# A change to a kernel

A Trainium2 kernel in raw Bass. Each change is traced through the code before it is run; then its result is given, and at the end why.

## The inputs

From the reference program:

~~~python
kernel_name = 'mk_decoder_preln_d1_seqx_r8_f31f26'
~~~

The reference program's inputs, by name, type and shape:

~~~text
x: float32 [16, 128, 128]
ctx_512: float32 [16, 128, 64]
L0_attn_A_log: float32 [128, 16]
L0_attn_D_param: float32 [128]
L0_attn_Wd: float32 [128, 128]
L0_attn_bd: float32 [128]
L0_attn_WB: float32 [128, 16]
L0_attn_bB: float32 [16]
L0_attn_WC: float32 [128, 16]
L0_attn_bC: float32 [16]
L0_attn_Wr: float32 [128, 4]
L0_attn_br: float32 [4]
L0_attn_up_w: float32 [4, 128, 512]
L0_attn_up_b: float32 [4, 512]
L0_attn_down_w: float32 [4, 512, 128]
L0_attn_down_b: float32 [4, 128]
L0_attn_ln_w: float32 [128]
L0_attn_ln_b: float32 [128]
L0_xattn_Wq: float32 [128, 128]
L0_xattn_bq: float32 [128]
L0_xattn_Wk: float32 [64, 128]
L0_xattn_bk: float32 [128]
L0_xattn_Wv: float32 [64, 128]
L0_xattn_bv: float32 [128]
L0_ffn_wg: float32 [128, 8]
L0_ffn_fc1_w: float32 [8, 512, 128]
L0_ffn_fc1_b: float32 [8, 512]
L0_ffn_fc2_w: float32 [8, 512, 128]
L0_ffn_fc2_b: float32 [8, 128]
L0_ffn_ln_gamma: float32 [128]
L0_ffn_ln_beta: float32 [128]
~~~

## The kernel

This version passes the check below. Parts that the changes do not touch are left out, as marked.

~~~python
from contextlib import ExitStack
import concourse.bass as bass
from concourse import mybir
ALU = mybir.AluOpType
ACT = mybir.ActivationFunctionType
AX = mybir.AxisListType
F32 = mybir.dt.float32
BF16 = mybir.dt.bfloat16
U32 = mybir.dt.uint32
I32 = mybir.dt.int32
P = 128
TILES = 16
GT = 4
PG = TILES // GT
GW = GT * P
SIZES = (4, 4, 4, 4)
G = len(SIZES)
START = [sum(SIZES[:g]) for g in range(G)]
TOKENS = TILES * P
NS = 16
UNITS = G * NS
CTXD = 64
E1 = 4
E2 = 8
FT = 4
HID = FT * P
NROW = 2 * NS + 1
CAP = 2 * int(1.25 * ((TOKENS + E2 - 1) // E2))
CT = CAP // P
SLOTS = E2 * CAP
LATE = SIZES[-1] * P
EARLY = CAP - LATE
EARLY_TOKENS = TOKENS - LATE
LT = LATE // P
# ... lines 35 to 37 left out
ROW = P + 1
# ... lines 39 to 42 left out
CLIP_H = 100.0
LOW = -3.0e38
# ... lines 45 to 55 stand in the diff
def mix_at(k, step):
    g, r = divmod(k - NS - 1 - step, NS)
    return g if r == 0 and 0 <= g < G else None
KV_SLOTS = [[NS * (g + 1) + r for r in (11, 12, 14)] for g in range(G - 2)]
KV_SLOTS += [[NS * (G - 1) + r for r in (3, 5, 6)], [NS * (G - 1) + r for r in (10, 14, 15)]]
def kv_at(k, step):
    at_step = [slots[step] for slots in KV_SLOTS]
    return at_step.index(k) if k in at_step else None
LATE_STEPS = {0: 0, 1: 0, 2: 1, 3: 1, 4: 2, 5: 3, 6: 4, 7: 5, 9: 6, 10: 6, 11: 7, 12: 8, 13: 9, 14: 10, 15: 11,
              16: 12, 17: 13, 18: 13, 19: 14, 20: 15, 21: 16, 22: 17}
LATE_PLACES = 20
def att_at(k, step):
    for g in range(G):
# ... lines 69 to 75 stand in the diff
    return range(0, START[2]) if g == 1 else tiles_of(g)
# ... lines 77 to 83 stand in the diff
    return G - 2 if k == FIRSTS_SLOT else next(
        (g for g in range(1, G) if g != G - 2 and att_at(k, 21) == g), None)
def firsts_at(k):
    found = []
    for g in range(1, G):
        first = next(s for s in range(NS * (G + 3)) if places_at(s) == g)
        for n, i in enumerate(counted(g)):
            if k == first + (n // 2 if g < G - 1 else 0):
# ... lines 92 to 100 stand in the diff
    with ExitStack() as st:
        def sb(name, shape, dt=F32):
            return st.enter_context(nc.sbuf_tensor(name, shape, dt))
        def sem(name):
            return st.enter_context(nc.semaphore(name))
# ... lines 106 to 111 left out
        yD = sb("yD", [P, TOKENS])
        acc = sb("acc", [P, TILES, P])
# ... lines 114 to 122 left out
        am = sb("am", [P, GT, P])
        a = sb("a", [P, A_RING, GT, P])
# ... lines 125 to 136 stand in the diff
        fc1raw = hid2[:].rearrange("p a b c -> p (a b c)")[:, 0:E2 * HID].rearrange(
# ... lines 138 to 143 stand in the diff
        yslot = sb("yslot", [P, 2, GW])
        first_y = yD[:, :].rearrange("p (i d) -> p i d", d=P)
        second_y = xT[:, :].rearrange("p (i d) -> p i d", d=P)
        blank = yslot[:].rearrange("p b n -> p (b n)")[:, 0:GT * ROW].rearrange("p (j n) -> p j n", n=ROW)
# ... lines 148 to 150 left out
        slot_no = sb("slot_no", [P, LT])
# ... lines 152 to 170 left out
        ident = sb("ident", [P, P])
        ident_bf = sb("ident_bf", [P, P], BF16)
        tri = sb("tri", [P, P], BF16)
        ones_bf = sb("ones_bf", [P, P], BF16)
        selid = sb("selid", [3 * NROW, NROW], BF16)
        iota8 = sb("iota8", [P, 8])
        nhalf = sb("nhalf", [P, TILES])
        vecs = sb("vecs", [NVEC, P])
        cols = sb("cols", [P, NVEC])
# ... lines 180 to 186 left out
        wv_sb = sb("wv_sb", [CTXD, P])
        wg_sb = sb("wg_sb", [P, E2])
# ... lines 189 to 195 stand in the diff
        vpe = sb("vpe", [P, TILES])
        nmr = sb("nmr", [P, TILES])
# ... lines 198 to 204 left out
        ix = sb("ix", [P, 2, TILES, 8], U32)
        ixf = sb("ixf", [P, 2, TILES, 8])
        dif = sb("dif", [P, 2, TILES, 10])
# ... lines 208 to 214 stand in the diff
        oh_bf = sb("oh_bf", [P, 2, TILES, 8], BF16)
        off = sb("off", [P, TILES + 1, 2, 8])
# ... lines 217 to 224 left out
        bank = [st.enter_context(nc.psum_tensor(f"bank{i}", [P, GW], F32)) for i in range(8)]
        C_BANK, MIX_BANK, DOWN_BANK, ATT_BANK = 1, 2, 5, 7
        PRE_BANK = MIX_BANK
        B_BANKS = (0, 3)
        UP_BANKS = (4, 6)
# ... lines 230 to 232 left out
        ld_moe1, ld_fc, ld_fb, ld_affine = sem("ld_moe1"), sem("ld_fc"), sem("ld_fb"), sem("ld_affine")
        dve_done = sem("dve_done")
# ... lines 235 to 251 left out
        a_done, B_ps, C_ps, y_started, summed = sem("a_done"), sem("B_ps"), sem("C_ps"), sem("y_started"), sem("summed")
        fcT_ps, fcT_done = sem("fcT_ps"), sem("fcT_done")
        ctxT_ps, ctxT_done = sem("ctxT_ps"), sem("ctxT_done")
# ... lines 255 to 261 stand in the diff
        zeroed, scattered = sem("zeroed"), sem("scattered")
# ... lines 263 to 267 left out
        y_sent = [sem(f"y_sent{k}") for k in range(2)]
# ... lines 269 to 275 stand in the diff
            return t[:, p * GW:(p + 1) * GW]
        def quads(p):
            return slice(p * GT, (p + 1) * GT)
        def width(g):
            return SIZES[g] * P
        def grp(t, g):
            return t[:, START[g] * P:START[g] * P + width(g)]
        def gsl(g):
            return slice(START[g], START[g] + SIZES[g])
# ... lines 285 to 298 left out
        def tiles3(t):
            return t.rearrange("p (j n) -> p j n", n=P)
        @block.vector
        def _(v):
            n = [0]
            def do(ins):
                ins.then_inc(dve_done, 1)
                n[0] += 1
                return n[0]
            def link(ins):
                v.wait_ge(dve_done, do(ins))
# ... lines 310 to 444 left out
            def one_hot(dst, sl, k, r):
                shape = [P, sl.stop - sl.start, 8]
                return v.tensor_tensor(dst, ixf[:, k, sl, r:r + 1].to_broadcast(shape),
                                       iota8[:].unsqueeze(1).to_broadcast(shape), ALU.is_equal)
            def route_first(g):
                v.wait_ge(lg_ps[0], g + 1)
                v.wait_ge(ld_w2, 16 * N_W2)
# ... lines 452 to 456 left out
            def inverse_sum(g, k):
                sl = csl(g) if k else gsl(g)
                v.wait_ge(ex_done[k], g if k else g + 1)
# ... lines 460 to 480 stand in the diff
                at["nmx", g] = n[0]
            def add_attention(g):
                v.wait_ge(p_done, g + 1)
                link(v.reciprocal(rps[:, gsl(g)], psums[:, gsl(g)]))
# ... lines 485 to 500 left out
            def choices(g):
                sl = csl(g)
                v.wait_ge(dve_done, at["ixf", 1, g])
# ... lines 504 to 519 left out
            def places(g):
# ... lines 521 to 523 left out
                cum = bank[count_bank(g)][:, 0:2 * ng * 8].rearrange("p (r i e) -> p r i e", r=2, i=ng)
                tot = bank[count_bank(g)][:, 2 * ng * 8:4 * ng * 8].rearrange("p (r i e) -> p r i e", r=2, i=ng)
# ... lines 526 to 585 left out
            def late_spots(g):
                sl = gsl(g)
                v.wait_ge(dve_done, n[0])
                for r, base in enumerate((from_low, from_top)):
                    do(v.tensor_tensor(ahead[:, sl, :] if r else loc[:, 0, sl, :], oh[:, r, sl, :],
                                       base[:].unsqueeze(1).to_broadcast([P, SIZES[g], 8]), ALU.mult))
                v.wait_ge(dve_done, n[0])
                for r, src in enumerate((loc[:, 0, sl, :], ahead[:, sl, :])):
# ... lines 594 to 602 stand in the diff
                if k == PRE0 + 1:
# ... lines 604 to 613 left out
                if (g := pre_at(k, 14)) is not None:
# ... lines 615 to 624 stand in the diff
                if (g := att_at(k, 3)) is not None:
                    ln_stats(x_tok, gsl(g), g, 2)
# ... lines 627 to 652 left out
                around(k)
# ... lines 654 to 659 stand in the diff
            drive(0)
# ... lines 661 to 703 left out
            def take_out(t):
                e, j = t // LT, t % LT
                v.wait_ge(dn2_ps, t + 1)
                if j == 0:
                    v.wait_ge(y_sent[e % 2], 16 * GT * (e // 2 + 1))
                do(v.tensor_tensor(yslot[:, e % 2, j * P:(j + 1) * P], bank[4 + t % 2][:, 0:P],
                                   fb_b[:, e, :], ALU.add))
                at["yslot", t] = n[0]
# ... lines 712 to 756 left out
        def _(sp):
            def load(dst, src, done):
                sp.dma_start(dst, src).then_inc(done, 16)
# ... lines 760 to 762 left out
            for dst, src in ((wd_sb[:], Wd), (Alog_sb[:], A_log), (wbc_sb[:, 0:NS], WB), (wbc_sb[:, NS:2 * NS], WC),
                             (bbc_b[:, 0:NS], everywhere(bB, NS)), (bbc_b[:, NS:2 * NS], everywhere(bC, NS))):
                load(dst, src, ld_w)
            for p in range(1, PG):
                load(x_tok[:, quads(p), :], x[quads(p)].rearrange("b t d -> t b d"), ld_x[p])
# ... lines 768 to 775 stand in the diff
            load(br_b[:], everywhere(br, E1), ld_w2)
            load(wq_sb[:], Wq, ld_w2)
            load(wk_sb[:], Wk, ld_w2)
            load(wv_sb[:], Wv, ld_w2)
            load(wg_sb[:], wg, ld_w2)
            load(ctx_tok[:], ctx.rearrange("b t d -> t b d"), ld_ctx)
            load(fc2[:], fc2_w.rearrange("e (t p) d -> p e t d", p=P), ld_fc)
            for q in range(QN):
# ... lines 784 to 794 stand in the diff
                    sp.wait_ge(dve_done, at["dest", e - 2])
                low = LATE0 + e * LATE
                sp.dma_start(xe_tok[:, e % 2, :, :], slots_in[low:low + LATE, :].rearrange(
                    "(j p) d -> p j d", p=P)).then_inc(ld_xe[e % 2], 16)
            for k in range(2):
                sp.wait_ge(y_sent[k], 16 * GT * (QN // 2))
# ... lines 801 to 804 left out
            for q in range(PG):
                sp.wait_ge(dve_done, at["out", q])
                sp.dma_start(out[quads(q)].rearrange("b t d -> t b d"), acc[:, quads(q), :]).then_inc(stored, 16)
            sp.wait_ge(stored, 16 * PG)
        @block.gpsimd
        def _(pool):
# ... lines 811 to 851 left out
            def inverse_root(sl, g, k):
# ... lines 853 to 861 left out
                pool.tensor_tensor(nmr[:, sl], nmr[:, sl], rstd[:, sl], ALU.mult).then_inc(rstd_done[k], 1)
# ... lines 863 to 877 left out
            def dispatch(r, i):
# ... lines 879 to 884 stand in the diff
                    pool.wait_ge(y_started, pre_of(g) + 1)
                else:
                    pool.wait_ge(summed, k)
                pool.wait_ge(dve_done, at["hc", k])
                pool.tensor_tensor(grp(yD, g), grp(yD, g), read_of(k), ALU.add).then_inc(summed, 1)
# ... lines 890 to 895 stand in the diff
                    inverse_root(slice(GT, TILES), 1, 0)
                if (g := pre_at(k, 5)) is not None and g:
                    split_rows(g)
                if (g := pre_at(k, 13)) is not None:
                    pool.wait_ge(normed[0], g + 1)
                    pool.wait_ge(ld_affine, 16 * N_AFFINE)
                    add_bias(quads(g), 1)
                if (g := pre_at(k, 7)) is not None:
                    pool.wait_ge(sp_ln, g + 1)
                    pool.wait_ge(relu_done, g + 1)
                    pool.tensor_tensor(quad(delta, g), quad(delta, g), z1[:], ALU.add).then_inc(delta_done, 1)
                if (g := pre_at(k, 8)) is not None:
                    pool.wait_ge(delta_done, g + 1)
                    pool.wait_ge(xT_done[0], g + 1)
                    pool.tensor_tensor(quad(u, g), quad(delta, g), quad(xT, g), ALU.mult).then_inc(u_done, 1)
                if (g := pre_at(k, 11)) is not None:
                    pool.wait_ge(dve_done, at["boundmax", g])
                    pool.wait_ge(absx_done, g + 1)
                    pool.tensor_tensor(z2[:], z2[:], absx[:], ALU.mult).then_inc(w_done, 1)
# ... lines 915 to 945 left out
            def send(half, j, to):
                pool.indirect_dma_start(y_rows[:], bass.IndirectOffsetOnAxis(ap=to, axis=0),
                                        yslot[:, half, j * P:(j + 1) * P], None, bounds_check=2 * TOKENS - 1,
                                        oob_is_err=False).then_inc(y_sent[half], 16)
# ... lines 950 to 963 left out
        def _(act):
            def load(dst, src, done):
                act.dma_start(dst, src).then_inc(done, 16)
# ... lines 967 to 970 left out
            act.wait_ge(ld_w, 16 * N_W)
            act.activation(Alog_sb[:], Alog_sb[:], ACT.Exp).then_inc(A_exp, 1)
            act.wait_ge(cols_ps, 1)
            act.activation(cols[:], bank[ATT_BANK][:, 0:NVEC], ACT.Copy).then_inc(cols_done, 1)
            act.wait_ge(cols_done, 1)
            act.wait_ge(const_done, N_CONST)
            def turn(k, g, dst, b):
                act.wait_ge(xT_ps[k], g + 1)
                act.activation(dst, bank[b][:, 0:dst.shape[-1]], ACT.Copy).then_inc(xT_done[k], 1)
# ... lines 980 to 993 left out
            def exp_scores(g, k):
# ... lines 995 to 1008 stand in the diff
                if (g := att_at(k, 1)) is not None:
                    normalize(1, g, gsl(g), acc, acc)
# ... lines 1011 to 1025 left out
                if (g := att_at(k, 10)) is not None:
                    act.wait_ge(dve_done, at["nmx", g])
                    for j, i in enumerate(tiles_of(g)):
                        act.activation(xn[:, i, :], bank[ATT_BANK][:, j * P:(j + 1) * P], ACT.Exp,
                                       bias=nmx[:, i:i + 1], accum_out=psums[:, i:i + 1]
                                       ).then_inc(p_done if j == SIZES[g] - 1 else p_step, 1)
# ... lines 1032 to 1037 left out
                if (g := pre_at(k, 4)) is not None:
# ... lines 1039 to 1041 left out
                    act.activation(z1[:], z0[:], ACT.Ln, bias=1.0).then_inc(sp_ln, 1)
# ... lines 1043 to 1048 left out
                if (g := pre_at(k, 3)) is not None:
# ... lines 1050 to 1052 left out
                    act.activation(z0[:], bank[MIX_BANK][:], ACT.Abs,
                                   bias=cols[:, C_BD:C_BD + 1]).then_inc(sp_exp, 1)
                    act.activation(quad(delta, g), bank[MIX_BANK][:], ACT.Relu,
                                   bias=cols[:, C_BD:C_BD + 1]).then_inc(relu_done, 1)
                if (g := pre_at(k, 7)) is not None:
                    act.wait_ge(rows_ps, g + 1)
                    if g >= 2:
                        act.wait_ge(summed, NS * (g - 1))
                    act.activation(rows[:, g % 2, :], bank[PRE_BANK][0:3 * NROW, 0:GW // 2].bitcast(BF16),
                                   ACT.Copy).then_inc(rows_done, 1)
                if (g := pre_at(k, 6)) is not None:
                    act.wait_ge(sp_ln, g + 1)
                    act.activation(absx[:], quad(xT, g), ACT.Abs).then_inc(absx_done, 1)
# ... lines 1066 to 1077 stand in the diff
                if (g := kv_at(k, 1)) is not None:
                    act.wait_ge(k_ps, g + 1)
                    if g == G - 1:
                        act.wait_ge(dve_done, at["bound", PG - 1])
                    act.activation(keys(g), bank[MIX_BANK][:, 0:width(g)], ACT.Identity,
                                   bias=cols[:, C_BK:C_BK + 1]).then_inc(k_done, 1)
                if (g := kv_at(k, 2)) is not None:
                    act.wait_ge(v_ps, g + 1)
                    act.activation(values(g), tiles3(bank[MIX_BANK][:, 0:width(g)]), ACT.Copy).then_inc(v_done, 1)
                if (g := att_at(k, 5)) is not None:
                    turn(1, g, grp(xT, g), ATT_BANK)
                if (g := att_at(k, 6)) is not None:
                    act.wait_ge(q_ps, g + 1)
                    act.activation(grp(yD, g), bank[ATT_BANK][:, 0:width(g)], ACT.Identity,
                                   bias=cols[:, C_BQ:C_BQ + 1]).then_inc(q_done, 1)
                if (g := att_at(k, 11)) is not None:
                    act.wait_ge(pT_ps, g + 1)
# ... lines 1095 to 1103 stand in the diff
                               ).then_inc(early_T, 1)
            for e in range(E2):
                for f in range(FT):
                    act.wait_ge(up1_ps, e + 1)
                    act.activation(hid1[:, e, f, :], bank[UP_BANKS[e % 2]][:, f * P:(f + 1) * P], ACT.Silu,
                                   bias=cols[:, C_FCB + e * FT + f:C_FCB + e * FT + f + 1]).then_inc(hid1_done, 1)
            def copy_expert(e):
                act.wait_ge(xeT_ps, e + 1)
                if e >= 2:
                    act.wait_ge(up2_ps, FT * (e - 1))
                act.activation(xeT[:, e % 2, :], bank[6 + e % 2][:], ACT.Copy).then_inc(xeT_done, 1)
# ... lines 1115 to 1121 left out
            for e in range(E2):
                for f in range(FT):
# ... lines 1124 to 1129 left out
                    act.activation(hid2[:, e % 2, f, 0:LATE], bank[m % 4][:],
                                   ACT.Silu, bias=cols[:, C_FCB + m:C_FCB + m + 1]).then_inc(hid2_done, 1)
# ... lines 1132 to 1142 left out
        def _(pe):
            pe.wait_ge(const_done, N_CONST)
            pe.wait_ge(ld_vec, 16 * N_VEC)
            pe.transpose(bank[ATT_BANK][:, 0:NVEC], vecs[:], ident[0:NVEC, 0:NVEC]).then_inc(cols_ps, 1)
            read = {MIX_BANK: None, C_BANK: (dve_done, at["hc", UNITS - 1]), ATT_BANK: (cols_done, 1)}
            def claim(b, reader):
                if read[b]:
                    pe.wait_ge(*read[b])
                read[b] = reader
                return bank[b]
# ... lines 1153 to 1166 left out
            def broadcast_row(b, row, g, done):
                p = pre_of(g)
                at_col = START[g] * P - p * GW
                pe.wait_ge(rows_done, p + 1)
# ... lines 1171 to 1191 stand in the diff
                    turn_xn(0, g, quads(g), PRE_BANK)
                if (g := pre_at(k, 3)) is not None:
                    o = claim(MIX_BANK, (relu_done, g + 1))
                    pe.wait_ge(ld_w, 16 * N_W)
# ... lines 1196 to 1218 left out
                if (g := pre_at(k, 13)) is not None:
                    o = claim(PRE_BANK, (dve_done, at["worst", g]))
                    pe.wait_ge(dve_done, at["bound", g])
                    pe.transpose(o[0:1, 0:P], bound[:, g:g + 1], ident[:]).then_inc(worst_ps, 1)
                if 0 <= (e := k - FC_SLOT) < E2:
                    o = claim(ATT_BANK, (fcT_done, e + 1))
                    pe.wait_ge(ld_fc, 16 * N_FC)
                    for f in range(FT):
                        ins = pe.transpose(o[:, f * P:(f + 1) * P], fc1raw[:, e, f, :], ident[:])
                    ins.then_inc(fcT_ps, 1)
                if k >= 0:
# ... lines 1230 to 1276 stand in the diff
                    if e % GT == 0:
# ... lines 1278 to 1282 left out
            def around_attention(k):
# ... lines 1284 to 1289 left out
                if (g := kv_at(k, 1)) is not None:
                    o = claim(MIX_BANK, (k_done, g + 1))
                    pe.matmul(o[:, 0:width(g)], wk_sb[:], ctxT[:, 0:width(g)], start=True, stop=True).then_inc(k_ps, 1)
# ... lines 1293 to 1300 left out
                if (g := att_at(k, 6)) is not None:
                    o = claim(ATT_BANK, (q_done, g + 1))
                    pe.matmul(o[:, 0:width(g)], wq_sb[:], grp(xT, g), start=True, stop=True).then_inc(q_ps, 1)
# ... lines 1304 to 1354 left out
            def early_down(e):
                pe.wait_ge(hid1_done, FT * (e + 1))
                if e == GT:
                    claim(MIX_BANK, None)
                for f in range(FT):
# ... lines 1360 to 1366 stand in the diff
                for f in range(FT):
                    if e >= 2 and f == 0:
                        pe.wait_ge(hid1_done, FT * (e - 1))
# ... lines 1370 to 1375 left out
            def turn_expert(e):
                pe.wait_ge(ld_xe[e % 2], 16 * (e // 2 + 1))
                if e == 0:
                    pe.wait_ge(hid1_done, FT * E2)
# ... lines 1380 to 1458 left out
~~~

## The check

Each version is built for the chip and then run in the instruction-level simulator with its race detector on. The run must end, and the outputs must be finite and agree with the reference within bounds. A version can fail by a data race, a semaphore race, a deadlock, NaN or inf, wrong values, a read of memory that it has not written, or a refusal by the build. The simulator fills memory that was never written with NaN and refuses most reads of bytes that still belong to an earlier tile.

## Change 1, to the kernel above

~~~diff
--- before.py
+++ after.py
@@ -45,11 +45,13 @@
 C_UPB, C_FCB, C_BD, C_D, C_BQ, C_BK = 0, 16, 48, 49, 50, 51
 NVEC = 52
 A_RING, A_BATCH, HC_RING, H_RING = 8, 4, 3, 3
+MT = GT + E1 - 1
+W_RING = 4
+SORTED = MT * P
+ATT_LAG = 25
 PRE0 = -NS
 def tiles_of(g):
     return range(START[g], START[g] + SIZES[g])
-def downs(g, e):
-    return 4 * START[g] + e * SIZES[g]
 def pre_at(k, step):
     p, r = divmod(k - PRE0 - step, NS)
     return p if r == 0 and 0 <= p < PG else None
@@ -69,7 +71,7 @@
         at_step = step if g < G - 2 else LATE_STEPS[step]
         if step >= 21 and g == G - 2:
             at_step = LATE_PLACES + step - 21
-        if k == NS * (g + 1) + 22 + at_step:
+        if k == NS * (g + 1) + ATT_LAG + at_step:
             return g
     return None
 def counted(g):
@@ -77,7 +79,7 @@
 def count_at(k, step):
     g = att_at(k, step)
     return None if g == 0 else g
-FIRSTS_SLOT = NS * G + 22
+FIRSTS_SLOT = NS * G + ATT_LAG
 SECONDS_SLOT = FIRSTS_SLOT + 1
 SECONDS_PARTS = {SECONDS_SLOT + 1: range(0, 2), SECONDS_SLOT + 3: range(2, 10), FIRSTS_SLOT + 9: range(10, 12)}
 def places_at(k):
@@ -92,9 +94,13 @@
                 found.append((g, i))
     return found
 FC_SLOT = 7
+TURN_STEP = 9
+UP_STEP = TURN_STEP + 1
+DOWN_STEP = UP_STEP + 1
+OUT_STEPS = (DOWN_STEP + GT, DOWN_STEP + MT)
 FIRST_SLOT = PRE0
-LAST_SLOT = NS * G + 22 + LATE_STEPS[22]
-EARLY_SLOT = NS * G + 22 + LATE_STEPS[20]
+LAST_SLOT = NS * G + ATT_LAG + LATE_STEPS[22]
+EARLY_SLOT = NS * G + ATT_LAG + LATE_STEPS[20]
 def decoder_layer(nc, x, ctx, A_log, D_param, Wd, bd, WB, bB, WC, bC, Wr, br, up_w, up_b, down_w,
                   down_b, ln_w, ln_b, Wq, bq, Wk, bk, Wv, bv, wg, fc1_w, fc1_b, fc2_w, fc2_b,
                   ln_gamma, ln_beta, out):
@@ -125,12 +131,35 @@
         by_gate = a[:].rearrange("p k j n -> p (k j) n")
         h = sb("h", [P, H_RING, GW])
         hc = sb("hc", [P, HC_RING, GW])
-        hid2 = sb("hid2", [P, 2, FT, CAP])
+        hid2 = sb("hid2", [P, 2, FT, LATE])
         hid = hid2[:, :, :, 0:GW]
         hid1 = hid2[:].rearrange("p a t n -> p (a t n)")[:, 0:E2 * FT * P].rearrange(
             "p (e t n) -> p e t n", e=E2, t=FT)
-        w1 = sb("w1", [P, E1, HID])
-        w2 = sb("w2", [P, E1, FT, P])
+        w1 = sb("w1", [P, W_RING, HID])
+        w2 = sb("w2", [P, W_RING, FT, P])
+        xsT = sb("xsT", [P, SORTED])
+        back = sb("back", [P, GT, P])
+        srt_in = [nc.dram_tensor(f"srt_in{g}", [SORTED, P], F32) for g in range(G)]
+        srt_out = [nc.dram_tensor(f"srt_out{g}", [SORTED, P], F32) for g in range(G)]
+        oh1 = sb("oh1", [P, GT, E1])
+        oh1_bf = sb("oh1_bf", [P, GT, E1], BF16)
+        rows128 = sb("rows128", [P, E1])
+        below = sb("below", [P, E1, E1])
+        count1 = sb("count1", [P, E1])
+        cmp1 = sb("cmp1", [P, E1, E1])
+        tiles1 = sb("tiles1", [P, E1])
+        first1 = sb("first1", [P, E1])
+        past1 = sb("past1", [P, E1])
+        off1 = sb("off1", [P, GT, E1])
+        loc1 = sb("loc1", [P, GT, E1])
+        spos = sb("spos", [P, GT])
+        sposu = sb("sposu", [P, TILES], U32)
+        whose = sb("whose", [P, MT, E1])
+        owner = sb("owner", [P, MT])
+        owner_no = sb("owner_no", [1, G, MT], I32)
+        owner_col = sb("owner_col", [8, 2, MT])
+        bias_of = sb("bias_of", [P, MT, FT, E1])
+        up_bias = sb("up_bias", [P, 2, MT, FT])
         fb_b = w1[:, 0:2, :].rearrange("p a (e d) -> p (a e) d", d=P)
         fc1T = sb("fc1T", [P, E2, HID])
         fc2 = sb("fc2", [P, E2, FT, P])
@@ -138,6 +167,8 @@
             "p (e t d) -> p e t d", e=E2, t=FT)
         xe_early = sb("xe_early", [P, E2, ROW])
         xe_tok = sb("xe_tok", [P, 2, LT, ROW])
+        xs_tok = xe_early[:].rearrange("p e n -> p (e n)")[:, 0:SORTED].rearrange("p (j d) -> p j d", d=P)
+        ys = xe_tok[:].rearrange("p b j n -> p (b j n)")[:, 0:SORTED].rearrange("p (j d) -> p j d", d=P)
         xe_flat = w2[:].rearrange("p e t d -> p (e t d)")
         xeT = xe_flat[:, 0:2 * LATE].rearrange("p (b n) -> p b n", b=2)
         xeT_early = xe_flat[:, 2 * LATE:2 * LATE + LATE0]
@@ -189,7 +220,6 @@
         bbc_b = sb("bbc_b", [P, 2 * NS])
         br_b = sb("br_b", [P, E1])
         bias1 = sb("bias1", [8, P])
-        gT = sb("gT", [8, GW])
         affine = sb("affine", [P, 5, P])
         stats = sb("stats", [P, TILES, 6])
         mv = sb("mv", [P, TILES, 2])
@@ -208,7 +238,6 @@
         ex = sb("ex", [P, 2, TILES, 10])
         zs = sb("zs", [P, 2, TILES])
         rz = sb("rz", [P, 2, TILES])
-        gate = sb("gate", [P, TILES, 8])
         g2 = sb("g2", [P, TILES, 2])
         den = sb("den", [P, TILES])
         oh = sb("oh", [P, 2, TILES, 8])
@@ -255,7 +284,11 @@
         k_ps, k_done, v_ps, v_done = sem("k_ps"), sem("k_done"), sem("v_ps"), sem("v_done")
         lg_ps = [sem(f"lg_ps{k}") for k in range(2)]
         ex_done = [sem(f"ex_done{k}") for k in range(2)]
-        gT_ps, gT_done, init_ps, init_done = sem("gT_ps"), sem("gT_done"), sem("init_ps"), sem("init_done")
+        yT_ps, yrow_done, cnt_ps = sem("yT_ps"), sem("yrow_done"), sem("cnt_ps")
+        cleared, sorted_in, ld_rows = sem("cleared"), sem("sorted_in"), sem("ld_rows")
+        xs_ps, xsT_done, evicted = sem("xs_ps"), sem("xsT_done"), sem("evicted")
+        st_rows, gathered = sem("st_rows"), sem("gathered")
+        ld_wt = [sem(f"ld_wt{r}") for r in range(W_RING)]
         up_ps, hid_done, dn_ps = sem("up_ps"), sem("hid_done"), sem("dn_ps")
         q_ps, q_done, sc_ps, p_step, p_done = sem("q_ps"), sem("q_done"), sem("sc_ps"), sem("p_step"), sem("p_done")
         pT_ps, pT_done, o_ps, cum_ps = sem("pT_ps"), sem("pT_done"), sem("o_ps"), sem("cum_ps")
@@ -269,7 +302,7 @@
         ld_y = [sem(f"ld_y{q}") for q in range(PG)]
         diag_done, sum_ps, stored = sem("diag_done"), sem("sum_ps"), sem("stored")
         block = st.enter_context(nc.Block())
-        N_W, N_W2, N_VEC, N_MOE1, N_FC, N_AFFINE = 6, 6, 6, 3, 2, 5
+        N_W, N_W2, N_VEC, N_MOE1, N_FC, N_AFFINE = 6, 6, 6, 1, 2, 5
         N_CONST = 13
         at = {}
         def quad(t, p):
@@ -460,21 +493,56 @@
                 v.wait_ge(dve_done, at["ixf", k, g])
                 link(v.tensor_reduce(zs[:, k, sl], ex[:, k, sl, 0:8], AX.X, ALU.add))
                 link(v.reciprocal(rz[:, k, sl], zs[:, k, sl]))
-            def gate_first(g):
+            def choose_expert(g):
+                v.wait_ge(dve_done, at["ixf", 0, g])
+                link(v.tensor_tensor(oh1[:], ixf[:, 0, gsl(g), 0:1].to_broadcast([P, GT, E1]),
+                                     iota8[:, 0:E1].unsqueeze(1).to_broadcast([P, GT, E1]), ALU.is_equal))
+                do(v.tensor_copy(oh1_bf[:], oh1[:]))
+                at["oh1", g] = n[0]
+            def sort_places(g):
                 sl = gsl(g)
-                inverse_sum(g, 0)
-                link(one_hot(gate[:, sl, :], sl, 0, 0))
-                do(v.tensor_tensor(gate[:, sl, :], gate[:, sl, :],
-                                   rz[:, 0, sl].unsqueeze(2).to_broadcast([P, SIZES[g], 8]), ALU.mult))
-                at["gate", g] = n[0]
-            def add_expert(g, e):
-                v.wait_ge(dn_ps, downs(g, e + 1))
-                v.wait_ge(init_done, g + 1)
-                v.wait_ge(dve_done, at["acc", g, e - 1] if e else at["gate", g])
+                square = [P, E1, E1]
+                v.wait_ge(cnt_ps, g + 1)
+                cum = bank[MIX_BANK][:, 0:GT * E1].rearrange("p (i e) -> p i e", e=E1)
+                tot = bank[MIX_BANK][:, GT * E1:2 * GT * E1].rearrange("p (i e) -> p i e", e=E1)
+                link(v.tensor_reduce(count1[:], tot.rearrange("p i e -> p e i"), AX.X, ALU.add))
+                link(v.tensor_tensor(cmp1[:], count1[:].unsqueeze(2).to_broadcast(square),
+                                     rows128[:].unsqueeze(1).to_broadcast(square), ALU.is_gt))
+                link(v.tensor_reduce(tiles1[:], cmp1[:], AX.X, ALU.add))
+                link(v.tensor_tensor(cmp1[:], below[:], tiles1[:].unsqueeze(1).to_broadcast(square), ALU.mult))
+                link(v.tensor_reduce(first1[:], cmp1[:], AX.X, ALU.add))
+                link(v.tensor_scalar(off1[:, 0, :], first1[:], float(P), -1.0, ALU.mult, ALU.add))
+                for j in range(GT - 1):
+                    link(v.tensor_tensor(off1[:, j + 1, :], off1[:, j, :], tot[:, j, :], ALU.add))
+                link(v.tensor_tensor(loc1[:], off1[:], cum, ALU.add))
+                at["cnt", g] = n[0]
+                link(v.tensor_tensor(loc1[:], loc1[:], oh1[:], ALU.mult))
+                link(v.tensor_reduce(spos[:], loc1[:], AX.X, ALU.add))
+                link(v.tensor_copy(sposu[:, sl], spos[:]))
+                at["spos", g] = n[0]
+            def sort_owners(g):
+                wide = [P, MT, E1]
+                link(v.tensor_tensor(past1[:], first1[:], tiles1[:], ALU.add))
+                link(v.tensor_tensor(whose[:], iota8[:, 0:MT].unsqueeze(2).to_broadcast(wide),
+                                     past1[:].unsqueeze(1).to_broadcast(wide), ALU.is_ge))
+                link(v.tensor_reduce(owner[:], whose[:], AX.X, ALU.add))
+                link(v.tensor_scalar_min(owner[:], owner[:], float(E1 - 1)))
+                link(v.tensor_copy(owner_no[:, g, :], owner[0:1, :]))
+                at["owner", g] = n[0]
+                do(v.tensor_scalar(owner_col[:, g % 2, :], owner[0:8, :], slot_no[0:8, 0:1], None, ALU.is_equal))
+                link(v.tensor_tensor(whose[:], owner[:].unsqueeze(2).to_broadcast(wide),
+                                     iota8[:, 0:E1].unsqueeze(1).to_broadcast(wide), ALU.is_equal))
+                link(v.tensor_tensor(bias_of[:], whose[:].unsqueeze(2).to_broadcast([P, MT, FT, E1]),
+                                     cols[:, C_UPB:C_UPB + E1 * FT].rearrange("p (e f) -> p f e", f=FT)
+                                     .unsqueeze(1).to_broadcast([P, MT, FT, E1]), ALU.mult))
+                link(v.tensor_reduce(up_bias[:, g % 2, :, :], bias_of[:], AX.X, ALU.add))
+                at["up_bias", g] = n[0]
+            def add_expert(g):
+                v.wait_ge(gathered, 16 * GT * (g + 1))
                 for j, i in enumerate(tiles_of(g)):
-                    do(v.scalar_tensor_tensor(acc[:, i, :], bank[DOWN_BANK][:, j * P:(j + 1) * P],
-                                              gate[:, i, e:e + 1], acc[:, i, :], ALU.mult, ALU.add))
-                at["acc", g, e] = n[0]
+                    do(v.scalar_tensor_tensor(acc[:, i, :], back[:, j, :], rz[:, 0, i:i + 1], acc[:, i, :],
+                                              ALU.mult, ALU.add))
+                at["acc", g] = n[0]
             def row_max(g):
                 v.wait_ge(sc_ps, g + 1)
                 do(v.tensor_reduce(nmx[:, gsl(g)], tiles3(bank[ATT_BANK][:, 0:width(g)]), AX.X, ALU.max, negate=True))
@@ -594,9 +662,8 @@
                     do(v.tensor_reduce(spot[:, r, sl], src, AX.X, ALU.add))
                 v.wait_ge(dve_done, n[0])
             def around(k):
-                for e in range(E1):
-                    if (g := mix_at(k, 4 * e + 9)) is not None:
-                        add_expert(g, e)
+                if (g := mix_at(k, ATT_LAG - 2)) is not None:
+                    add_expert(g)
                 if k == PRE0:
                     v.wait_ge(ld_x[0], 16)
                     ln_stats(x_tok, quads(0), 0, 0)
@@ -615,10 +682,14 @@
                     decide(g)
                 if (g := mix_at(k, 1)) is not None:
                     route_first(g)
+                if (g := mix_at(k, 2)) is not None:
+                    choose_expert(g)
                 if (g := mix_at(k, 4)) is not None:
-                    gate_first(g)
+                    sort_places(g)
+                    sort_owners(g)
+                    inverse_sum(g, 0)
                 if (g := att_at(k, 0)) is not None:
-                    v.wait_ge(dve_done, at["acc", g, E1 - 1])
+                    v.wait_ge(dve_done, at["acc", g])
                     ln_stats(acc, gsl(g), g, 1)
                 if (g := att_at(k, 2)) is not None:
                     add_normed(g)
@@ -654,6 +725,9 @@
             link(v.memset(lg[:], LOW))
             link(v.memset(off[:, 0, :, :], 0.0))
             v.wait_ge(const_done, N_CONST)
+            link(v.tensor_scalar_mul(rows128[:], iota8[:, 0:E1], float(P)))
+            link(v.tensor_tensor(below[:], iota8[:, 0:E1].unsqueeze(1).to_broadcast([P, E1, E1]),
+                                 iota8[:, 0:E1].unsqueeze(2).to_broadcast([P, E1, E1]), ALU.is_lt))
             link(v.tensor_scalar(home[:], iota8[:], float(LATE), float(LATE0), ALU.mult, ALU.add))
             for k in range(FIRST_SLOT, 0):
                 slot(k)
@@ -768,8 +842,6 @@
             for k, t in enumerate((ln_w, ln_b, ln_gamma, ln_beta, bv)):
                 load(affine[:, k, :], everywhere(t, P), ld_affine)
             load(fc1raw, fc1_w.rearrange("e (t p) d -> p e t d", p=P), ld_fc)
-            load(w1[:], up_w.rearrange("e d f -> d e f"), ld_moe1)
-            load(w2[:], down_w.rearrange("e (t p) d -> p e t d", p=P), ld_moe1)
             sp.wait_ge(const_done, N_CONST)
             load(bias1[0:E1, :], down_b, ld_moe1)
             load(wr_sb[:], Wr, ld_w2)
@@ -784,11 +856,35 @@
                 load(slots_in[q * GW:(q + 1) * GW, :].rearrange("(p r) d -> p r d", p=P), blank, zeroed)
             for q in range(2 * PG):
                 load(y_rows[q * GW:(q + 1) * GW, :].rearrange("(p r) d -> p r d", p=P), blank[:, :, 0:P], zeroed)
-            sp.wait_ge(up_ps, G * E1 * FT)
+            for g in range(G):
+                load(srt_in[g][0:GW, :].rearrange("(p r) d -> p r d", p=P), blank[:, :, 0:P], cleared)
+                load(srt_in[g][GW:SORTED, :].rearrange("(p r) d -> p r d", p=P), blank[:, 0:E1 - 1, 0:P], cleared)
+            def weights(g, j, e):
+                t = g * MT + j
+                r = t % W_RING
+                if t >= W_RING:
+                    sp.wait_ge(dn_ps, t - W_RING + 1)
+                load(w1[:, r, :], up_w[bass.ds(e, 1), :, :].rearrange("e d f -> d (e f)"), ld_wt[r])
+                load(w2[:, r, :, :], down_w[bass.ds(e, 1), :, :].rearrange("e (t p) d -> p (e t) d", p=P), ld_wt[r])
+            for g in range(G):
+                sp.wait_ge(dve_done, at["owner", g])
+                for j in range(MT):
+                    if j == W_RING:
+                        sp.wait_ge(sorted_in, 16 * GT * (g + 1))
+                        if g:
+                            sp.wait_ge(xs_ps, g)
+                        load(xs_tok, srt_in[g][:].rearrange("(j p) d -> p j d", p=P), ld_rows)
+                    weights(g, j, sp.value_load(owner_no[0:1, g, j:j + 1], min_val=0, max_val=E1 - 1))
+                for half, (lo, hi) in enumerate(((0, GT), (GT, MT))):
+                    sp.wait_ge(evicted, 2 * g + half + 1)
+                    load(srt_out[g][lo * P:hi * P, :].rearrange("(j p) d -> p j d", p=P), ys[:, lo:hi, :], st_rows)
+            sp.wait_ge(up_ps, G * MT)
             sp.dma_start(fb_b, fc2_b.rearrange("(o e) d -> o e d", o=1).broadcast_to([P, E2, P])).then_inc(ld_fb, 16)
             sp.wait_ge(scattered, 16 * 2 * START[G - 1])
+            sp.wait_ge(xs_ps, G)
             sp.dma_start(xe_early[:], slots_in[0:LATE0, :].rearrange("(e p) d -> p e d", p=P)).then_inc(ld_early, 16)
             sp.wait_ge(scattered, 16 * 2 * TILES)
+            sp.wait_ge(st_rows, 16 * 2 * G)
             for e in range(E2):
                 if e >= 2:
                     sp.wait_ge(xeT_ps, e - 1)
@@ -879,6 +975,23 @@
                 pool.indirect_dma_start(slots_in[:], bass.IndirectOffsetOnAxis(ap=posu[:, r, i:i + 1], axis=0),
                                         xrow[:, i, :], None, bounds_check=SLOTS - 1,
                                         oob_is_err=False).then_inc(scattered, 16)
+            def sort_rows(g):
+                if g == 0:
+                    pool.wait_ge(cleared, 16 * 2 * G)
+                pool.wait_ge(yrow_done, g + 1)
+                pool.wait_ge(dve_done, at["spos", g])
+                for i in tiles_of(g):
+                    pool.indirect_dma_start(srt_in[g][:], bass.IndirectOffsetOnAxis(ap=sposu[:, i:i + 1], axis=0),
+                                            acc[:, i, :], None, bounds_check=SORTED - 1,
+                                            oob_is_err=False).then_inc(sorted_in, 16)
+            def fetch_rows(g):
+                pool.wait_ge(st_rows, 16 * 2 * (g + 1))
+                if g:
+                    pool.wait_ge(dve_done, at["acc", g - 1])
+                for j, i in enumerate(tiles_of(g)):
+                    pool.indirect_dma_start(back[:, j, :], None, srt_out[g][:],
+                                            bass.IndirectOffsetOnAxis(ap=sposu[:, i:i + 1], axis=0),
+                                            bounds_check=SORTED - 1, oob_is_err=False).then_inc(gathered, 16)
             def add_state(k):
                 g = k // NS
                 if k % NS == 0:
@@ -890,6 +1003,10 @@
             for k in range(FIRST_SLOT, LAST_SLOT + 1):
                 if 0 <= k - 1 < UNITS:
                     add_state(k - 1)
+                if (g := mix_at(k, OUT_STEPS[1] + 1)) is not None:
+                    fetch_rows(g)
+                if (g := mix_at(k, 5)) is not None:
+                    sort_rows(g)
                 if k == PRE0:
                     inverse_root(quads(0), 0, 0)
                 if k == PRE0 + 1:
@@ -995,14 +1112,24 @@
                 sl = csl(g) if k else gsl(g)
                 act.wait_ge(dve_done, at["dif", k, g])
                 act.activation(ex[:, k, sl, :], dif[:, k, sl, :], ACT.Exp).then_inc(ex_done[k], 1)
-            def silu(g, i):
-                e, f = i // FT, i % FT
-                m = g * E1 + e
-                act.wait_ge(up_ps, m * FT + f + 1)
-                if f == 0 and m >= 2:
-                    act.wait_ge(dn_ps, downs((m - 2) // E1, (m - 2) % E1 + 1))
-                act.activation(hid[:, m % 2, f, 0:width(g)], bank[UP_BANKS[f % 2]][:, 0:width(g)], ACT.Silu,
-                               bias=cols[:, C_UPB + i:C_UPB + i + 1]).then_inc(hid_done, 1)
+            def silu(g, j):
+                t = g * MT + j
+                act.wait_ge(up_ps, t + 1)
+                if j == 0:
+                    act.wait_ge(dve_done, at["up_bias", g])
+                if t >= 2:
+                    act.wait_ge(dn_ps, t - 1)
+                for f in range(FT):
+                    ins = act.activation(hid[:, t % 2, f, 0:P], bank[UP_BANKS[t % 2]][:, f * P:(f + 1) * P], ACT.Silu,
+                                         bias=up_bias[:, g % 2, j, f:f + 1])
+                ins.then_inc(hid_done, 1)
+            def take_out(g, half):
+                lo, hi = (0, GT) if half == 0 else (GT, MT)
+                act.wait_ge(dn_ps, g * MT + hi)
+                if g:
+                    act.wait_ge(st_rows, 16 * 2 * g)
+                act.activation(ys[:, lo:hi, :], tiles3(bank[DOWN_BANK][:, 0:(hi - lo) * P]), ACT.Copy
+                               ).then_inc(evicted, 1)
             for k in range(FIRST_SLOT, LAST_SLOT + 1):
                 if (g := pre_at(k, 1)) is not None:
                     normalize(0, g, quads(g), xn, x_tok)
@@ -1066,12 +1193,14 @@
                 if 0 <= (e := k - FC_SLOT) < E2:
                     act.wait_ge(fcT_ps, e + 1)
                     act.activation(fc1T[:, e, :], bank[ATT_BANK][:], ACT.Copy).then_inc(fcT_done, 1)
-                if (g := mix_at(k, 6)) is not None:
-                    act.wait_ge(gT_ps, g + 1)
-                    act.activation(gT[:, 0:width(g)], bank[MIX_BANK][0:8, 0:width(g)], ACT.Copy).then_inc(gT_done, 1)
-                if (g := mix_at(k, 8)) is not None:
-                    act.wait_ge(init_ps, g + 1)
-                    act.activation(acc[:, gsl(g), :], tiles3(bank[MIX_BANK][:, 0:width(g)]), ACT.Copy).then_inc(init_done, 1)
+                if (g := mix_at(k, 0)) is not None:
+                    act.wait_ge(yT_ps, g + 1)
+                    act.activation(acc[:, gsl(g), :], tiles3(bank[DOWN_BANK][:]), ACT.Copy).then_inc(yrow_done, 1)
+                if (g := mix_at(k, TURN_STEP)) is not None:
+                    act.wait_ge(xs_ps, g + 1)
+                    for half, (lo, hi) in enumerate(((0, GT), (GT, MT))):
+                        act.activation(xsT[:, lo * P:hi * P], bank[UP_BANKS[half]][:, 0:(hi - lo) * P], ACT.Copy
+                                       ).then_inc(xsT_done, 1)
                 if (g := kv_at(k, 0)) is not None:
                     act.wait_ge(ctxT_ps, g + 1)
                     act.activation(ctxT[:, 0:width(g)], bank[MIX_BANK][0:CTXD, 0:width(g)], ACT.Copy).then_inc(ctxT_done, 1)
@@ -1095,9 +1224,12 @@
                     act.activation(grp(xT, g), bank[ATT_BANK][:, 0:width(g)], ACT.Copy).then_inc(pT_done, 1)
                 if (g := att_at(k, 15)) is not None:
                     turn(2, g, grp(xT, g), ATT_BANK)
-                for i in range(E1 * FT):
-                    if (g := mix_at(k, i)) is not None:
-                        silu(g, i)
+                for j in range(MT):
+                    if (g := mix_at(k, UP_STEP + j)) is not None:
+                        silu(g, j)
+                for half in range(2):
+                    if (g := mix_at(k, OUT_STEPS[half])) is not None:
+                        take_out(g, half)
             for h2 in range(EQ):
                 act.wait_ge(early_ps, h2 + 1)
                 act.activation(xeT_early[:, h2 * GW:(h2 + 1) * GW], bank[B_BANKS[h2]][:], ACT.Copy
@@ -1171,21 +1303,30 @@
                 pe.matmul(bank[b][:, 0:width(g)], selid[:, row:row + 1].to_broadcast([3 * NROW, P]),
                           rows[:, p % 2, at_col:at_col + width(g)],
                           start=True, stop=True).then_inc(done, 1)
-            def up(g, i):
-                e, f = i // FT, i % FT
-                m = (g * E1 + e) * FT + f
-                if m >= 2:
-                    pe.wait_ge(hid_done, m - 1)
-                pe.matmul(bank[UP_BANKS[f % 2]][:, 0:width(g)], w1[:, e, f * P:(f + 1) * P], grp(yD, g),
-                          start=True, stop=True).then_inc(up_ps, 1)
-            def down(g, e, j):
-                m = g * E1 + e
-                pe.wait_ge(hid_done, (m + 1) * FT)
-                if j == 0 and m:
-                    pe.wait_ge(dve_done, at["acc", (m - 1) // E1, (m - 1) % E1])
+            def up(g, j):
+                t = g * MT + j
+                b = bank[UP_BANKS[t % 2]]
+                pe.wait_ge(xsT_done, 2 * (g + 1))
+                pe.wait_ge(ld_wt[t % W_RING], 32 * (t // W_RING + 1))
+                if t >= 2:
+                    pe.wait_ge(hid_done, t - 1)
                 for f in range(FT):
-                    ins = pe.matmul(bank[DOWN_BANK][:, j * P:(j + 1) * P], hid[:, m % 2, f, j * P:(j + 1) * P],
-                                    w2[:, e, f, :], start=(f == 0), stop=(f == FT - 1))
+                    ins = pe.matmul(b[:, f * P:(f + 1) * P], w1[:, t % W_RING, f * P:(f + 1) * P],
+                                    xsT[:, j * P:(j + 1) * P], start=True, stop=True)
+                ins.then_inc(up_ps, 1)
+            def down(g, j):
+                t = g * MT + j
+                o = bank[DOWN_BANK][:, j % GT * P:(j % GT + 1) * P]
+                pe.wait_ge(hid_done, t + 1)
+                if j == 0:
+                    pe.wait_ge(yrow_done, g + 1)
+                if j == GT:
+                    pe.wait_ge(evicted, 2 * g + 1)
+                pe.matmul(o, owner_col[0:E1, g % 2, j:j + 1].to_broadcast([E1, P]), bias1[0:E1, :],
+                          start=True, stop=False)
+                for f in range(FT):
+                    ins = pe.matmul(o, hid[:, t % 2, f, 0:P], w2[:, t % W_RING, f, :],
+                                    start=False, stop=(f == FT - 1))
                 ins.then_inc(dn_ps, 1)
             def around(k):
                 if (g := pre_at(k, 2)) is not None:
@@ -1230,47 +1371,44 @@
                     around_attention(k)
                     around_mixture(k)
             def next_up(k):
-                for i in range(E1 * FT):
-                    if (g := mix_at(k, i)) is not None:
-                        if i == 0:
-                            pe.wait_ge(ld_moe1, 16 * N_MOE1)
-                            pe.wait_ge(summed, NS * (g + 1))
-                        up(g, i)
+                for j in range(MT):
+                    if (g := mix_at(k, UP_STEP + j)) is not None:
+                        up(g, j)
             def around_mixture(k):
                 if (g := mix_at(k, 0)) is not None:
                     o = claim(MIX_BANK, (dve_done, at["lg", 0, g]))
                     pe.wait_ge(ld_w2, 16 * N_W2)
-                    for j in range(SIZES[g]):
-                        i = START[g] + j
-                        if j == 0:
-                            pe.wait_ge(summed, NS * (g + 1))
+                    pe.wait_ge(summed, NS * (g + 1))
+                    for j, i in enumerate(tiles_of(g)):
                         ins = pe.matmul(o[:, j * E1:(j + 1) * E1], yD[:, i * P:(i + 1) * P], wr_sb[:],
                                         start=True, stop=True)
                     ins.then_inc(lg_ps[0], 1)
-                if (g := mix_at(k, 6)) is not None:
-                    o = claim(MIX_BANK, (gT_done, g + 1))
-                    pe.wait_ge(dve_done, at["gate", g])
-                    for j in range(SIZES[g]):
-                        ins = pe.transpose(o[0:8, j * P:(j + 1) * P], gate[:, START[g] + j, :], ident[:])
-                    ins.then_inc(gT_ps, 1)
-                for half in range(2):
-                    if (g := mix_at(k, 7 + half)) is None:
-                        continue
-                    o = bank[MIX_BANK] if half else claim(MIX_BANK, (init_done, g + 1))
-                    if half == 0:
-                        pe.wait_ge(gT_done, g + 1)
-                    for j in range(half * SIZES[g] // 2, (half + 1) * SIZES[g] // 2):
-                        i = START[g] + j
-                        pe.matmul(o[:, j * P:(j + 1) * P], yD[:, i * P:(i + 1) * P], ident[:],
-                                  start=True, stop=False)
-                        ins = pe.matmul(o[:, j * P:(j + 1) * P], gT[:, j * P:(j + 1) * P], bias1[:],
-                                        start=False, stop=True)
-                    if half:
-                        ins.then_inc(init_ps, 1)
-                for e in range(E1):
-                    for j in range(GT):
-                        if (g := mix_at(k, 4 * e + 5 + j)) is not None and j < SIZES[g]:
-                            down(g, e, j)
+                    if g:
+                        pe.wait_ge(evicted, 2 * g)
+                    for j, i in enumerate(tiles_of(g)):
+                        ins = pe.transpose(bank[DOWN_BANK][:, j * P:(j + 1) * P], yD[:, i * P:(i + 1) * P], ident[:])
+                    ins.then_inc(yT_ps, 1)
+                if (g := mix_at(k, 3)) is not None:
+                    o = claim(MIX_BANK, (dve_done, at["cnt", g]))
+                    pe.wait_ge(dve_done, at["oh1", g])
+                    pe.matmul(o[:, 0:GT * E1], tri[:], oh1_bf[:].rearrange("p i e -> p (i e)"), start=True, stop=True)
+                    pe.matmul(o[:, GT * E1:2 * GT * E1], ones_bf[:], oh1_bf[:].rearrange("p i e -> p (i e)"),
+                              start=True, stop=True).then_inc(cnt_ps, 1)
+                if (g := mix_at(k, TURN_STEP)) is not None:
+                    pe.wait_ge(ld_rows, 16 * (g + 1))
+                    if g:
+                        pe.wait_ge(hid_done, MT * g)
+                    else:
+                        pe.wait_ge(ld_moe1, 16 * N_MOE1)
+                    for j in range(MT):
+                        ins = pe.transpose(bank[UP_BANKS[j // GT]][:, j % GT * P:(j % GT + 1) * P],
+                                           xs_tok[:, j, :], ident[:])
+                    ins.then_inc(xs_ps, 1)
+                for j in range(MT):
+                    if (g := mix_at(k, DOWN_STEP + j)) is not None:
+                        if j == 0:
+                            pe.wait_ge(dve_done, at["up_bias", g])
+                        down(g, j)
             def turn_early():
                 pe.wait_ge(ld_early, 16)
                 for e in range(E2):
@@ -1360,7 +1498,7 @@
                     ins = pe.matmul(bank[EARLY_BANKS[e // GT]][:, e % GT * P:(e % GT + 1) * P], hid1[:, e, f, :],
                                     fc2[:, e, f, :], start=(f == 0), stop=(f == FT - 1))
                 ins.then_inc(dn1_ps, 1)
-            pe.wait_ge(dve_done, at["acc", G - 1, E1 - 1])
+            pe.wait_ge(dve_done, at["acc", G - 1])
             for e in range(E2):
                 if e % GT == 0:
                     pe.wait_ge(early_T, e // GT + 1)
~~~

### Trace

1. The diff, hunk by hunk.
 - Constants: MT = 7, W_RING = 4, SORTED = 896, ATT_LAG = 25; `downs` goes.
 - `att_at`, FIRSTS_SLOT, LAST_SLOT and EARLY_SLOT move from lag 22 to 25.
 - TURN_STEP = 9, UP_STEP = 10, DOWN_STEP = 11, OUT_STEPS = (15, 18).
 - Buffers: `hid2` shrinks; `w1`/`w2` become a 4-slot ring; `xsT`, `back`, the sort scratch, `owner*` and `up_bias` arrive with DRAM `srt_in`/`srt_out`; `xs_tok` aliases `xe_early`, `ys` aliases `xe_tok`; `gT` and `gate` go.
 - Semaphores: gT/init ones are replaced by yT_ps, yrow_done, cnt_ps, cleared, sorted_in, ld_rows, xs_ps, xsT_done, evicted, st_rows, gathered, ld_wt[4]. N_MOE1 becomes 1.
 - Vector: `choose_expert`, `sort_places`, `sort_owners`, a new `add_expert`; `rows128` and `below` constants.
 - SP: clearing, dynamic weight loads, row loads and stores.
 - Pool: `sort_rows`, `fetch_rows`.
 - ACT: new `silu`, `take_out`, the yT copy into `acc`, the xsT copies.
 - PE: new `up` and `down`; transposes into DOWN_BANK (5) and UP_BANKS (4, 6); counting in MIX_BANK (2).

2. Do the shrunk and aliased buffers fit? CAP = 2*int(1.25*256) = 640 and LATE = 512. `hid2` holds 2*4*512 = 4096 elements; `fc1raw` needs 8*512 = 4096 and `hid1` 8*4*128 = 4096. `xs_tok` and `ys` need 896 of 1032. The new bytes (xsT 3584, back 2048, small ones) are about balanced by hid2's 4096 lost, gT's 2048 and gate's 512. Space is no concern.

3. Does the sort stay within seven tiles? `cmp1` counts the k with count > 128k, which is ceil(count/128). Four experts over 512 tokens give at most 4 + 3 = 7. `below[e, e']` is 1 for e' < e, so `first1` is an exclusive prefix. `owner` is capped at 3. The `-1.0` in `off1` presumes an inclusive `tri`; the lines that build `tri` are left out, as are those that fill `slot_no`.

4. Is the weight ring guarded? Tile t uses r = t % 4; SP waits `dn_ps, t - W_RING + 1`. For t = 4 that is dn_ps >= 1, so down(0,0) has finished with slot 0. PE waits `ld_wt[t % W_RING], 32 * (t // W_RING + 1)`, both loads in full. Since t + 4 is issued only after down(t), no later increment can fill an earlier wait. The last, t = 27, waits 32*7 on slot 3, which has had tiles 3, 7, ..., 27, seven of them. The ring holds.

5. Are the DRAM bounce buffers ordered? `cleared` gets 8 loads, 128 = 16*2*4, before Pool's first scatter. SP waits `sorted_in, 16 * GT * (g + 1)` before loading `xs_tok`; g = 0 needs 64 from four scatters. Stores wait `evicted`, and `fetch_rows` waits `st_rows` at 32*(g+1). `add_expert` waits `gathered` at 64*(g+1). Full counts are used each time, which is what the Trainium skill's DMA page requires, since intermediate values do not tell which bytes have landed. The late reuse of `xe_early` waits `xs_ps, G`, and that of `xe_tok` waits `st_rows` at 128.

6. Do the banks keep readers and writers apart? down(g,4) reuses column 0 of bank 5 and waits `evicted, 2 * g + 1`, while ACT's first half reads it after dn_ps 7g+4. xs transposes for g > 0 wait `hid_done, MT * g`. The yT transposes for g > 0 wait `evicted, 2 * g`, protecting bank 5. The protection is present; whether it can be met at that place in PE's program remains open.

7. Slots of PE by hand. `mix_at(k, step)` gives g at k = 17 + step + 16g.
 - Group 0: logits and yT at k = 17, counting at 20, turn at 26, ups at 26 to 32 (one slot ahead, through `next_up`), downs at 28 + j, which is 28 to 34 for j = 0..6.
 - So down(0,4) is at 32, down(0,5) at 33, down(0,6) at 34.
 - Group 1: logits and yT, step 0, at k = 33.

 The group period is 16 slots, and the last down is at step 17, one slot into the next group's step 0.

8. Can group 1's wait at k = 33 be met? Inside `around_mixture(33)` the first block runs with g = 1: after the logit matmuls, `if g: pe.wait_ge(evicted, 2 * g)` asks for evicted >= 2. Only `take_out` increments `evicted`, once per half. The second increment is `take_out(0, 1)`, with lo, hi = 4, 7, and it begins with `act.wait_ge(dn_ps, g * MT + hi)`, dn_ps >= 7. `dn_ps` gets one increment per `down`, at its last matmul. By the wait at k = 33 PE has issued down(0,0) to down(0,4): five.

9. Could the remaining downs precede the wait? down(0,5) also belongs to k = 33, but its loop stands at the end of `around_mixture`, after the mix-0 block. down(0,6) belongs to k = 34. `next_up` issues only `up`. PE's program is therefore: wait evicted >= 2, then down(0,5), later down(0,6). A wait in an engine's own instruction stream holds what follows it. The reordering the Trainium skill grants TensorE is only the pull-ahead of weight loads; matmuls stay in program order, so the downs cannot pass.

10. Might another increment supply the second eviction? `take_out(0,0)` at k = 32 needs dn_ps >= 4 and gives evicted = 1, so down(0,4) proceeds. `take_out(0,1)` sits at ACT's k = 35 and needs dn_ps = 7. `evicted` is a new semaphore named only in added lines, and nothing else raises it. PE waits for ACT's eviction; that eviction waits for two matmul groups behind PE's wait. The cycle involves no data or timing.

11. Remaining places. The `owner_col` and `up_bias` parity is safe, since sort_owners(g+2) at k = 16g+53 follows add_expert(g) at 16g+40 on the same queue. `back` is reused after `at["acc", g - 1]`. The PSUM source of ACT's yT copy is guarded by `yT_ps` and, before down(g,0), by `yrow_done`. Nothing printed before slot 33 shows a race or an unwritten read.

12. Weighing: the group-1 transposes wait for an eviction that needs down(0,5) and down(0,6), both later in PE's order. That is certain on every schedule. The unprinted contents of `tri` and `slot_no` could affect values, which never get compared. The forecast is a hang at PE's slot 33.

Verdict before the run: it deadlocks (chance of passing: 3 in 100).

### Result

The version deadlocked.

~~~text
DeadlockException: Deadlock detected!
simulate(): machine quiescent with 35 timeline(s) still parked — deadlock:
  core 0 I-12718: parked on SemWait { wait: SyncWait { sync_type: semaphore, id: 181, ant_name: Some("evicted"), wait_mode: sem_ge_imm, wait_value: Some(2), wait_reg: None }, receive_overhead_ns: 0 }
  core 0 I-13349: parked on SemWait { wait: SyncWait { sync_type: semaphore, id: 112, ant_name: Some("dve_done"), wait_mode: sem_ge_imm, wait_value: Some(226), wait_reg: None }, receive_overhead_ns: 35 }
  core 0 I-14195: parked on SemWait { wait: SyncWait { sync_type: semaphore, id: 173, ant_name: Some("yT_ps"), wait_mode: sem_ge_imm, wait_value: Some(2), wait_reg: None }, receive_overhead_ns: 8 }
  core 0 I-15247: parked on SemWait { wait: SyncWait { sync_type: semaphore, id: 181, ant_name: Some("evicted"), wait_mode: sem_ge_imm, wait_value: Some(2), wait_reg: None }, receive_overhead_ns: 29 }
[cut]
~~~

## Trying a fix

Steps 8 to 10 found this. The printed part shows `evicted` at 2, wanted by PE's transposes and by SP's second store, and ACT parked on `yT_ps` at 2. ACT's copy also precedes `take_out(0, 1)`, so both ends must move past slots 34 and 35.

~~~diff
--- before.py
+++ after.py
@@ -1194,5 +1194,5 @@
                     act.wait_ge(fcT_ps, e + 1)
                     act.activation(fc1T[:, e, :], bank[ATT_BANK][:], ACT.Copy).then_inc(fcT_done, 1)
-                if (g := mix_at(k, 0)) is not None:
+                if (g := mix_at(k, 4)) is not None:
                     act.wait_ge(yT_ps, g + 1)
                     act.activation(acc[:, gsl(g), :], tiles3(bank[DOWN_BANK][:]), ACT.Copy).then_inc(yrow_done, 1)
@@ -1384,4 +1384,5 @@
                                         start=True, stop=True)
                     ins.then_inc(lg_ps[0], 1)
+                if (g := mix_at(k, 3)) is not None:
                     if g:
                         pe.wait_ge(evicted, 2 * g)
~~~

For group 1 the transposes stand at PE slot 36, after down(0,6) at 34 and the eviction at ACT slot 35. ACT copies at 37, before Pool's `sort_rows` at 38 and down(1,0) at 44. Later groups keep the same spacing. No count or buffer changes. The risk is what the hang hid: the later groups, the left-out `tri` and `slot_no`, the dynamic loads and the tail after the slots. That leaves a moderate margin. Chance of passing: 70 in 100.

The patched version passed the check.

The pass confirms that PE, ACT and SP get past the second eviction in all groups, and bears out what was left open about the tail; the patched version was not run on a chip. It cures the fault. It gives up three slots of lead for the transposes and four for the copy, leaving one slot before `sort_rows`. "both ends must move past slots 34 and 35" holds only while the transposes use `DOWN_BANK`; sending them through a claimed `MIX_BANK` instead would be another way to remove the wait.

## Why change 1 failed

The deciding rule is program order: a wait holds what follows it on its engine. The Trainium skill's TensorE page lets only weight loads move ahead of matmuls, and its hang page lists unsatisfiable waits as a cause. Before the change the mixture used `DOWN_BANK` only for downs, each expert's first but the very first waiting on sums of downs already issued, and `acc` was filled through `MIX_BANK`. A chip would hang too (not run).

The trace in hindsight. The forecast of a hang was right. Steps 7 to 10 decided it, and they hold.

Recounted: 28 to 34 for group 0's downs, 33 for the wait and 35 for the second eviction; in the patched version 36 for the transposes and 37 for the copy; seven load pairs on slot 3; 4096 elements in `hid2`.

Step 10 leaves out a shorter arm: ACT parks at its own slot 33, before it comes to slot 35. Moving the transposes alone would therefore not have been enough. The passing run also answers what step 3 left open: with `tri` and `slot_no` as the left-out lines fill them, the values agree with the reference within its bounds.

To carry over. When a software-pipelined schedule reuses a buffer across groups, here a PSUM bank, lay the slots of the last producers of group g beside the wait of group g + 1 on the same engine: a wait for the eviction must not precede the instructions that the eviction needs, here the matmuls. Do the same on the evicting engine, whose own earlier waits can hold the eviction back.
